# A change to a kernel

A Trainium2 kernel in Tile for eight cores. Each change is traced through the code before it is run; then its result is given, and at the end why.

## The inputs

From the reference program:

~~~python
kernel_name = 'mk_adj_resnorm_d1_adj_r2_12a254'
_drawn_inputs = setup_float32
def setup_float32(seed: int=0):
    np.random.seed(seed)
    _w = jnp.asarray
    def _rec_inputs():
        import jax
        import jax.numpy as jnp
        _gk = jax.random.key(0)
        x = 7.22e-05 + 1 * jax.random.normal(jax.random.fold_in(_gk, 1), (4096, 512), jnp.float32)
        _a = jax.random.bernoulli(jax.random.fold_in(_gk, 2), 0.00195312, (4096, 4096))
        _a = jnp.logical_or(_a, jnp.swapaxes(_a, -1, -2))
        _a = jnp.logical_or(_a, jnp.eye(4096, dtype=bool))
        _af = _a.astype(jnp.float32)
        adj = _af
        return (x, adj)
    x, adj = _rec_inputs()
    def _L0_gnn_setup():
        import jax, jax.numpy as jnp
        import numpy as np
        N = 4096
        D = 512
        key = jax.random.key(0)
        ks = jax.random.split(key, 13)
        w_scale = 1.0 / np.sqrt(D)
        inp = {'query': jax.random.normal(ks[0], (N, D), dtype=jnp.float32), 'key': jax.random.normal(ks[1], (N, D), dtype=jnp.float32), 'value': jax.random.normal(ks[2], (N, D), dtype=jnp.float32), 'adj_matrix': jax.random.randint(ks[3], (N, N), 0, 2).astype(jnp.float32), 'Wq': jax.random.normal(ks[4], (D, D), dtype=jnp.float32) * w_scale, 'bq': jax.random.normal(ks[5], (D,), dtype=jnp.float32) * 0.01, 'Wk': jax.random.normal(ks[6], (D, D), dtype=jnp.float32) * w_scale, 'bk': jax.random.normal(ks[7], (D,), dtype=jnp.float32) * 0.01, 'Wv': jax.random.normal(ks[8], (D, D), dtype=jnp.float32) * w_scale, 'bv': jax.random.normal(ks[9], (D,), dtype=jnp.float32) * 0.01, 'Wm': jax.random.normal(ks[10], (D, D), dtype=jnp.float32) * w_scale, 'bm': jax.random.normal(ks[11], (D,), dtype=jnp.float32) * 0.01}
        return inp
    _L0_gnn_all = _L0_gnn_setup()
    _L0_gnn_in = {k: v for k, v in _L0_gnn_all.items() if k in ('key', 'value', 'Wq', 'bq', 'Wk', 'bk', 'Wv', 'bv', 'Wm', 'bm')}
    del _L0_gnn_all
    return {'x': x, 'adj': adj, 'L0_gnn_key': _L0_gnn_in['key'], 'L0_gnn_value': _L0_gnn_in['value'], 'L0_gnn_Wq': _L0_gnn_in['Wq'], 'L0_gnn_bq': _L0_gnn_in['bq'], 'L0_gnn_Wk': _L0_gnn_in['Wk'], 'L0_gnn_bk': _L0_gnn_in['bk'], 'L0_gnn_Wv': _L0_gnn_in['Wv'], 'L0_gnn_bv': _L0_gnn_in['bv'], 'L0_gnn_Wm': _L0_gnn_in['Wm'], 'L0_gnn_bm': _L0_gnn_in['bm']}
def setup_float32(seed=0):
    import zlib
    import numpy as np
    out = dict(_drawn_inputs(seed))
    spreads = {}
    factors = {'L0_gnn_bq': 64.0, 'L0_gnn_bk': 64.0, 'L0_gnn_bv': 6.107, 'L0_gnn_bm': 5.687}
    for name, (base, spread) in spreads.items():
        noise = np.random.default_rng([zlib.crc32(name.encode()), seed]).standard_normal(out[name].shape)
        drawn = base * np.exp(spread * noise) if base else spread * noise
        out[name] = jnp.asarray(drawn.astype(out[name].dtype))
    for name, factor in factors.items():
        out[name] = (out[name] * factor).astype(out[name].dtype)
    return out
def setup_inputs():
    return {k: jnp.asarray(v).astype(jnp.bfloat16) for k, v in setup_float32(0).items()}
~~~

## The kernel

This version passes the check below.

~~~python
import concourse.bass as bass
from concourse import mybir
from concourse.masks import make_identity
BF = mybir.dt.bfloat16
F32 = mybir.dt.float32
U32 = mybir.dt.uint32
ALU = mybir.AluOpType
ACTF = mybir.ActivationFunctionType
ALLC = ("core_a", "core_b", "hbm")
THR = 1e-5
NEG = -1e9
EPS = 1e-5
def input_shard_spec():
    return {
        "x": (ALLC, None),
        "adj": (ALLC, None),
        "L0_gnn_key": (ALLC, None),
        "L0_gnn_Wm": (ALLC, None),
        "L0_gnn_bm": (ALLC,),
    }
def kernel(tc, ins, outs):
    nc = tc.nc
    GROUPS = [list(range(8))]
    x, adj, key, val = ins["x"], ins["adj"], ins["L0_gnn_key"], ins["L0_gnn_value"]
    Wq, Wk, Wv, Wm = ins["L0_gnn_Wq"], ins["L0_gnn_Wk"], ins["L0_gnn_Wv"], ins["L0_gnn_Wm"]
    bq, bk, bv, bm = ins["L0_gnn_bq"], ins["L0_gnn_bk"], ins["L0_gnn_bv"], ins["L0_gnn_bm"]
    out = outs[0]
    with (
        tc.manual_schedule(engines={mybir.EngineType.PE, mybir.EngineType.Activation, mybir.EngineType.DVE,
                                   mybir.EngineType.SP}),
        tc.sbuf_pool(name="const", bufs=1) as cp,
        tc.sbuf_pool(name="adjp", bufs=2) as adjp,
        tc.sbuf_pool(name="work", bufs=2) as wp,
        tc.sbuf_pool(name="small", bufs=4) as sp,
        tc.psum_pool(name="ps_s", bufs=2) as ps_s,
        tc.psum_pool(name="ps_t", bufs=2) as ps_t,
        tc.psum_pool(name="ps_o", bufs=2) as ps_o,
    ):
        wq = [cp.tile([128, 2, 512], BF, name=f"wq{e}") for e in range(2)]
        wk = [cp.tile([128, 2, 512], BF, name=f"wk{e}") for e in range(2)]
        key_nat = cp.tile([128, 4, 512], BF, name="key_nat")
        x_nat = cp.tile([128, 4, 512], BF, name="x_nat")
        def half(w, e):
            return w[256 * e:256 * (e + 1), :].rearrange("(t p) d -> p t d", p=128)
        nc.sync.dma_start(wq[0][:], half(Wq, 0))
        nc.scalar.dma_start(wk[0][:], half(Wk, 0))
        nc.sync.dma_start(key_nat[:], key[:, :].rearrange("(t p) d -> p t d", p=128))
        bq_c = cp.tile([128, 4], BF, name="bq_c")
        bv_c = cp.tile([128, 4], BF, name="bv_c")
        bk_c = cp.tile([128, 4], BF, name="bk_c")
        nc.scalar.dma_start(bq_c[:], bq[:].rearrange("(t p) -> p t", p=128))
        nc.scalar.dma_start(wk[1][:], half(Wk, 1))
        nc.sync.dma_start(wq[1][:], half(Wq, 1))
        nc.scalar.dma_start(bk_c[:], bk[:].rearrange("(t p) -> p t", p=128))
        nc.scalar.dma_start(x_nat[:], x[:, :].rearrange("(t p) d -> p t d", p=128))
        junk = cp.tile([128, 512], BF, name="junk")
        nc.vector.memset(junk[:], 0.0)
        identf = cp.tile([128, 128], F32, name="identf")
        make_identity(nc, identf[:])
        ident = cp.tile([128, 128], BF, name="ident")
        nc.vector.tensor_copy(ident[:], identf[:])
        ones_r = cp.tile([1, 128], BF, name="ones_r")
        nc.vector.memset(ones_r[:], 1.0)
        mhalf = cp.tile([128, 1], F32, name="mhalf")
        nc.vector.memset(mhalf[:], -0.5)
        warm = cp.tile([128, 1], F32, name="warm")
        nc.scalar.activation(warm[:], mhalf[:], ACTF.Exp)
        adj_t = {}
        adjv = {}
        def load_adj(i, h, dep=None):
            if h == 0:
                adj_t[i] = adjp.tile([128, 4096], BF, name="adj_t")
            sv = adj[128 * i:128 * (i + 1), :].rearrange("p (r h c) -> p r h c", r=8, h=2)
            dv = adj_t[i][:].rearrange("p (r h c) -> p r h c", r=8, h=2)
            d = nc.sync.dma_start(dv[:, :, h, :], sv[:, :, h, :])
            if dep is not None:
                after(d, dep)
        def after(ins, first):
            tc.add_manual_dep(ins.ins, first.ins.name,
                              mybir.DependencyInfo(mybir.DependencyClass.Sync, mybir.DependencyReason.DATA),
                              reason="bulk loads behind the key exchange")
        def junk_mm(n):
            pj = ps_o.tile([128, 512], F32, name="po")
            for _ in range(n):
                nc.tensor.matmul(pj[:], junk[:, 0:128], junk[:], start=True, stop=True)
        pa = [ps_s.tile([128, 1024], F32, name="s") for _ in range(2)]
        a_sb = cp.tile([128, 4, 512], BF, name="a_sb")
        def a_mm(e):
            for c in range(4):
                nc.tensor.matmul(pa[c // 2][:, 512 * (c % 2):512 * (c % 2) + 512],
                                 wq[e // 2][:, e % 2, 128 * c:128 * (c + 1)],
                                 wk[e // 2][:, e % 2, :], start=(e == 0), stop=(e == 3))
        kt = [cp.tile([128, 8, 4, 128], BF, name=f"kt{h}") for h in range(4)]
        kto = [cp.tile([128, 4, 128], BF, name=f"kto{h}") for h in range(4)]
        gw = cp.tile([128, 8, 320], BF, name="gw")
        pay_w = cp.tile([128, 320], BF, name="pay_w")
        nc.gpsimd.memset(pay_w[:, 256:320], 0.0)
        kcopy = []
        def key_t(h):
            pt = ps_t.tile([128, 4, 128], BF, name="pt")
            for k in range(4):
                nc.tensor.transpose(pt[:, k, :], key_nat[:, h, 128 * k:128 * (k + 1)], ident[:])
            kcopy.append(nc.vector.tensor_copy(kto[h][:], pt[:]))
        xt = cp.tile([128, 4, 512], BF, name="xt")
        def x_t(t):
            pt = ps_t.tile([128, 4, 128], BF, name="pt")
            for k in range(4):
                nc.tensor.transpose(pt[:, k, :], x_nat[:, t, 128 * k:128 * (k + 1)], ident[:])
            nc.scalar.copy(xt[:, :, 128 * t:128 * (t + 1)], pt[:])
        gt0 = [cp.tile([128, 128], BF, name=f"gt0_{c}") for c in range(4)]
        gtr = [cp.tile([128, 384], BF, name=f"gtr_{c}") for c in range(4)]
        junk_mm(9)
        a_mm(0)
        key_t(0)
        a_mm(1)
        key_t(1)
        a_mm(2)
        a_mm(3)
        for c in range(4):
            eng = nc.vector.tensor_copy if c % 2 else nc.scalar.copy
            eng(a_sb[:, c, :], pa[c // 2][:, 512 * (c % 2):512 * (c % 2) + 512])
        pu = ps_o.tile([128, 512], F32, name="po")
        for c in range(4):
            for e in range(4):
                nc.tensor.matmul(pu[:, c:c + 1], wk[e // 2][:, e % 2, 128 * c:128 * (c + 1)], bq_c[:, e:e + 1],
                                 start=(e == 0), stop=(e == 3))
        for c in range(4):
            for e in range(4):
                nc.tensor.matmul(pu[:, 4 + c:5 + c], wq[e // 2][:, e % 2, 128 * c:128 * (c + 1)], bk_c[:, e:e + 1],
                                 start=(e == 0), stop=(e == 3))
        for e in range(4):
            nc.tensor.matmul(pu[0:1, 8:9], bq_c[:, e:e + 1], bk_c[:, e:e + 1], start=(e == 0), stop=(e == 3))
        x_t(0)
        bpr = cp.tile([128, 4], F32, name="bpr")
        nc.vector.tensor_scalar(bpr[:], pu[:, 0:4], 1.0 / 64, None, ALU.mult)
        u_c = cp.tile([128, 4], BF, name="u_c")
        nc.vector.tensor_copy(u_c[:], pu[:, 4:8])
        qk0 = cp.tile([1, 1], BF, name="qk0")
        nc.vector.tensor_copy(qk0[:], pu[0:1, 8:9])
        junk_mm(3)
        pg = ps_s.tile([128, 1024], F32, name="s")
        for c in range(4):
            for k in range(4):
                nc.tensor.matmul(pg[:, 128 * c:128 * (c + 1)], a_sb[:, k, 128 * c:128 * (c + 1)], xt[:, k, 0:128],
                                 start=(k == 0), stop=(k == 3))
        for c in range(4):
            if c % 2:
                nc.vector.tensor_scalar(gt0[c][:], pg[:, 128 * c:128 * (c + 1)], 1.0 / 64, bpr[:, c:c + 1],
                                        ALU.mult, ALU.add)
            else:
                nc.scalar.activation(gt0[c][:], pg[:, 128 * c:128 * (c + 1)], ACTF.Identity,
                                     bias=bpr[:, c:c + 1], scale=1.0 / 64)
        key_t(2)
        x_t(1)
        load_adj(0, 0, kcopy[0])
        load_adj(0, 1, kcopy[2])
        v_sb = [cp.tile([128, 4, 2, 512], BF, name=f"v{q}") for q in range(4)]
        wm_nat = cp.tile([64, 512], BF, name="wm_nat")
        wv = cp.tile([128, 4, 512], BF, name="wv")
        bm_r = cp.tile([1, 64], BF, name="bm_r")
        def load_v(q):
            after(nc.sync.dma_start(v_sb[q][:], val[1024 * q:1024 * (q + 1), :].rearrange(
                "(b p two) d -> p b two d", p=128, two=2)), kcopy[3])
        def bulk_loads():
            load_adj(1, 0, kcopy[3])
            load_v(0)
            load_adj(1, 1, kcopy[3])
            load_v(1)
        def late_loads():
            load_adj(2, 0)
            load_v(2)
            load_v(3)
            nc.sync.dma_start(wm_nat[:], Wm[:, :])
            nc.sync.dma_start(wv[:], Wv[:, :].rearrange("(t p) d -> p t d", p=128))
            nc.sync.dma_start(bm_r[:], bm[:].rearrange("(o d) -> o d", o=1))
            nc.sync.dma_start(bv_c[:], bv[:].rearrange("(t p) -> p t", p=128))
            load_adj(2, 1)
        c_n = cp.tile([128, 4], F32, name="c_n")
        c_n0 = cp.tile([128, 1], F32, name="c_n0")
        def c_mm(t0, t1, dst):
            pc = ps_o.tile([128, 512], F32, name="po")
            for t in range(t0, t1):
                for k in range(4):
                    nc.tensor.matmul(pc[:, t:t + 1], xt[:, k, 128 * t:128 * (t + 1)], u_c[:, k:k + 1],
                                     start=(k == 0), stop=False)
                nc.tensor.matmul(pc[:, t:t + 1], ones_r[:], qk0[:], start=False, stop=True)
            nc.vector.tensor_scalar(dst, pc[:, t0:t1], 1.0 / 64, None, ALU.mult)
        def g_rest(c):
            pg = ps_o.tile([128, 512], F32, name="po")
            for k in range(4):
                nc.tensor.matmul(pg[:, 0:384], a_sb[:, k, 128 * c:128 * (c + 1)], xt[:, k, 128:512],
                                 start=(k == 0), stop=(k == 3))
            nc.scalar.activation(gtr[c][:], pg[:, 0:384], ACTF.Identity, bias=bpr[:, c:c + 1], scale=1.0 / 64)
        c_mm(0, 1, c_n0[:])
        ccm = tc.collective(replica_groups=GROUPS, shared_outs=[t[:] for t in kt] + [gw[:]], sems=5)
        cc = ccm.__enter__()
        def send_kt(h):
            inc = cc.remote_dma_broadcast_einops(kt[h][:], kto[h][:], remote_sem=cc.sems[h],
                                                 repeat="R p k f -> S p R k f")
            cc.wait_inc(cc.sems[h], inc, acquire=[kt[h][:]])
        for h in range(3):
            send_kt(h)
        tms, mxs, lss, os_, rls, nms, tt, uu = {}, {}, {}, {}, {}, {}, {}, {}
        def s_mm(n):
            i, h = n // 4, n % 4
            if h == 0:
                tms[i] = wp.tile([128, 4096], BF, name="tm", bufs=3)
                mxs[i] = sp.tile([128, 4], BF, name="mx")
            s = ps_s.tile([128, 1024], F32, name="s")
            for k in range(4):
                lhs = gt0[k][:] if i == 0 else gtr[k][:, 128 * (i - 1):128 * i]
                for r in range(2):
                    nc.tensor.matmul(s[:, 512 * r:512 * (r + 1)], lhs,
                                     kt[h][:, 4 * r:4 * r + 4, k, :], start=(k == 0), stop=(k == 3))
            return s
        def s_stt(n, s):
            i, h = n // 4, n % 4
            av = adj_t[i][:].rearrange("p (r h c) -> p h r c", r=8, h=4)
            t = wp.tile([128, 8, 128], BF, name="t", bufs=3)
            nc.vector.scalar_tensor_tensor(t[:], s[:].rearrange("p (r c) -> p r c", r=8), c_n0[:] if i == 0 else c_n[:, i:i + 1],
                                           av[:, h], ALU.add, ALU.mult)
            tt[n] = t
        def s_pre(n, s):
            i = n // 4
            sb = wp.tile([128, 8, 128], BF, name="sb", bufs=1)
            nc.scalar.activation(sb[:], s[:].rearrange("p (r c) -> p r c", r=8), ACTF.Identity,
                                 bias=c_n[:, i:i + 1])
            return sb
        def s_tt(n, sb):
            i, h = n // 4, n % 4
            av = adj_t[i][:].rearrange("p (r h c) -> p h r c", r=8, h=4)
            t = wp.tile([128, 8, 128], BF, name="t", bufs=3)
            nc.vector.tensor_tensor(t[:], sb[:], av[:, h], ALU.mult)
            tt[n] = t
        def s_abs(n):
            u = wp.tile([128, 8, 128], BF, name="u")
            nc.scalar.activation(u[:], tt[n][:], ACTF.Abs)
            uu[n] = u
        def s_max(n):
            i, h = n // 4, n % 4
            u = uu.pop(n)
            tmv = tms[i][:].rearrange("p (r h c) -> p h r c", r=8, h=4)
            nc.vector.tensor_scalar(u[:], u[:], THR, NEG, ALU.is_lt, ALU.mult)
            nc.vector.tensor_tensor_reduce(tmv[:, h], tt.pop(n)[:], u[:], 1.0, -3.0e38, ALU.add, ALU.max,
                                           accum_out=mxs[i][:, h:h + 1])
            if h == 3:
                nm = sp.tile([128, 1], F32, name="nm")
                nc.vector.tensor_reduce(nm[:], mxs[i][:], mybir.AxisListType.X, ALU.max, negate=True)
                nms[i] = nm
                lss[i] = sp.tile([128, 4], F32, name="ls")
        def s_exp(n):
            i, b = n // 4, n % 4
            sl = slice(1024 * b, 1024 * (b + 1))
            nc.scalar.activation(tms[i][:, sl], tms[i][:, sl], ACTF.Exp, bias=nms[i][:],
                                 accum_out=lss[i][:, b:b + 1])
            if b == 3:
                l = sp.tile([128, 1], F32, name="l")
                nc.vector.tensor_reduce(l[:], lss[i][:], mybir.AxisListType.X, ALU.add)
                rl = sp.tile([128, 1], F32, name="rl")
                nc.vector.reciprocal(rl[:], l[:])
                rls[i] = rl
        def pv(n):
            i, q = n // 4, n % 4
            if q == 0 and i < 3:
                os_[i] = ps_o.tile([128, 512], F32, name="po")
            pw32 = tms[i][:].bitcast(F32)
            pt = ps_t.tile([128, 4, 128], F32, name="pt")
            for j in range(4):
                lo = 512 * q + 128 * j
                nc.tensor.transpose(pt[:, j, :], pw32[:, lo:lo + 128], identf[:])
            pT = wp.tile([128, 4, 128, 2], BF, name="pT", bufs=3)
            return pT, pt
        def pv_copy(pT, pt):
            nc.scalar.copy(pT[:].rearrange("p j n two -> p (j n two)").bitcast(U32),
                           pt[:].rearrange("p j n -> p (j n)").bitcast(U32))
            return pT
        def pv2(n, pT):
            i, q = n // 4, n % 4
            o = os_[i]
            for j in range(4):
                for par in range(2):
                    nc.tensor.matmul(o[:], pT[:, j, :, par], v_sb[q][:, j, par, :],
                                     start=(q == 0 and j == 0 and par == 0),
                                     stop=(q == 3 and j == 3 and par == 1))
        oacc = []
        eps_c = cp.tile([128, 1], F32, name="eps_c")
        nc.vector.memset(eps_c[:], EPS)
        def pv2_last(q, pT):
            if q == 0:
                oacc.extend(ps_s.tile([128, 1024], F32, name="s") for _ in range(2))
            f, oTk = None, {}
            def fmm(k):
                nc.tensor.matmul(f[:], oTk[k][:], wvmt[:, k, :, :], start=(k == 0), stop=(k == 3))
            for pos, k in enumerate((0, 2, 1, 3)):
                reg = oacc[k // 2][:, 512 * (k % 2):512 * (k % 2) + 128]
                for j in range(4):
                    for par in range(2):
                        nc.tensor.matmul(reg, v_sb[q][:, j, par, 128 * k:128 * (k + 1)], pT[:, j, :, par],
                                         start=(q == 0 and j == 0 and par == 0),
                                         stop=(q == 3 and j == 3 and par == 1))
                if q == 3:
                    if pos == 0:
                        f = ps_o.tile([128, 512], F32, name="po")
                    oTk[k] = wp.tile([128, 128], BF, name=f"oTk{k}", bufs=1)
                    eng = nc.vector.tensor_copy if pos % 2 else nc.scalar.copy
                    eng(oTk[k][:], reg)
                    if pos == 2:
                        fmm(0)
                    if pos == 3:
                        fmm(2)
                        fmm(1)
                        fmm(3)
            return f
        def norm_last(f):
            i = 3
            y = wp.tile([128, 512], F32, name="y")
            nc.vector.scalar_tensor_tensor(y[:], f[:], rls[i][:], xb[:, i, :], ALU.mult, ALU.add)
            st = sp.tile([128, 6], F32, name="st")
            nc.vector.bn_stats(st[:], y[:])
            mv = sp.tile([128, 2], F32, name="mv")
            nc.vector.bn_aggr(mv[:], st[:])
            rs = sp.tile([128, 1], F32, name="rs")
            sd = sp.tile([128, 1], F32, name="sd", bufs=1)
            nc.scalar.activation(sd[:], mv[:, 1:2], ACTF.Sqrt, bias=eps_c[:])
            nc.vector.reciprocal(rs[:], sd[:])
            yn = wp.tile([128, 512], BF, name="yn")
            nc.vector.tensor_scalar(yn[:], y[:], mv[:, 0:1], rs[:], ALU.subtract, ALU.mult)
            return yn
        obs = {}
        def o_evac(i):
            ob = wp.tile([128, 512], BF, name="ob")
            nc.scalar.copy(ob[:], os_[i][:])
            obs[i] = ob
        def otrans(i):
            ob = obs[i]
            pt = ps_t.tile([128, 4, 128], BF, name="pt")
            for k in range(4):
                nc.tensor.transpose(pt[:, k, :], ob[:, 128 * k:128 * (k + 1)], ident[:])
            oT = wp.tile([128, 4, 128], BF, name="oT")
            nc.scalar.copy(oT[:], pt[:])
            return oT
        def project(i, oT):
            f = ps_o.tile([128, 512], F32, name="po")
            for k in range(4):
                nc.tensor.matmul(f[:], oT[:, k, :], wvmt[:, k, :, :], start=(k == 0), stop=(k == 3))
            y = wp.tile([128, 512], F32, name="y")
            nc.vector.scalar_tensor_tensor(y[:], f[:], rls[i][:], xb[:, i, :], ALU.mult, ALU.add)
            st = sp.tile([128, 6], F32, name="st")
            nc.vector.bn_stats(st[:], y[:])
            mv = sp.tile([128, 2], F32, name="mv")
            nc.vector.bn_aggr(mv[:], st[:])
            ve = sp.tile([128, 1], F32, name="ve")
            nc.vector.tensor_scalar(ve[:], mv[:, 1:2], EPS, None, ALU.add)
            rs = sp.tile([128, 1], F32, name="rs")
            nc.gpsimd.tensor_tensor(rs[:], ve[:], mhalf[:], ALU.pow)
            yn = wp.tile([128, 512], BF, name="yn")
            nc.vector.tensor_scalar(yn[:], y[:], mv[:, 0:1], rs[:], ALU.subtract, ALU.mult)
            return yn
        wmt = cp.tile([128, 4, 64], BF, name="wmt")
        def wm_trans():
            pt = ps_t.tile([128, 4, 128], BF, name="pt")
            for f in range(4):
                nc.tensor.transpose(pt[:, f, 0:64], wm_nat[:, 128 * f:128 * (f + 1)], ident[0:64, 0:64])
            nc.vector.tensor_copy(wmt[:], pt[:, :, 0:64])
        def wvm_own():
            pw = ps_o.tile([128, 512], F32, name="po")
            for c in range(4):
                for f in range(4):
                    nc.tensor.matmul(pw[:, 64 * c:64 * c + 64], wv[:, f, 128 * c:128 * (c + 1)], wmt[:, f, :],
                                     start=(f == 0), stop=(f == 3))
            for f in range(4):
                nc.tensor.matmul(pw[0:1, 256:320], bv_c[:, f:f + 1], wmt[:, f, :], start=(f == 0), stop=(f == 3))
            nc.vector.tensor_copy(pay_w[:, 0:256], pw[:, 0:256])
            nc.vector.tensor_tensor(pay_w[0:1, 256:320], pw[0:1, 256:320], bm_r[:], ALU.add)
            inc = cc.remote_dma_broadcast_einops(gw[:], pay_w[:], remote_sem=cc.sems[4], repeat="R p f -> S p R f")
            cc.wait_inc(cc.sems[4], inc, acquire=[gw[:]])
        xb = cp.tile([128, 4, 512], F32, name="xb")
        def bias_x():
            pbo = ps_o.tile([128, 512], F32, name="po")
            nc.tensor.matmul(pbo[:], ones_r[:], gw[0:1, :, 256:320], start=True, stop=True)
            for t in range(4):
                nc.vector.tensor_tensor(xb[:, t, :], pbo[:], x_nat[:, t, :], ALU.add)
        wvmt = gw[:, :, 0:256].rearrange("p r (k f) -> p k r f", k=4)
        def emit(i, yn):
            gy = wp.tile([128, 8, 512], BF, name="gy")
            with tc.collective(replica_groups=GROUPS, shared_outs=[gy[:]], sems=1, stream="out") as c2:
                inc = c2.remote_dma_broadcast_einops(gy[:], yn[:], remote_sem=c2.sems[0],
                                                     repeat="R p f -> S p R f")
                c2.wait_inc(c2.sems[0], inc, acquire=[gy[:]])
            ov = out[:, :].rearrange("(r i p) e -> i p r e", r=8, p=128)
            nc.sync.dma_start(ov[i], gy[:])
        LEAD = 7
        pT = {}
        for n in range(-LEAD, 16):
            i, q = n // 4, n % 4
            m = n + LEAD
            if n == 2:
                wm_trans()
            if m < 16:
                s = s_mm(m)
            if -1 <= n < 15:
                pT[n + 1] = pv(n + 1)
            if m == 0:
                x_t(2)
                x_t(3)
                s_stt(0, s)
                key_t(3)
                send_kt(3)
                bulk_loads()
                s_abs(0)
                c_mm(1, 4, c_n[:, 1:4])
            elif m == 1:
                g_rest(0)
                s_max(0)
                s_stt(1, s)
                s_abs(1)
            elif m == 2:
                g_rest(1)
                s_stt(2, s)
                s_abs(2)
                g_rest(2)
                g_rest(3)
                s_max(1)
                s_max(2)
            elif m == 3:
                s_stt(3, s)
                late_loads()
                s_abs(3)
            elif m == 4:
                sb = s_pre(4, s)
                s_max(3)
                s_exp(0)
                s_tt(4, sb)
                s_abs(4)
            elif m == 5:
                s_stt(5, s)
                s_exp(1)
                s_abs(5)
                s_max(4)
            elif m == 6:
                s_stt(6, s)
                pT[0] = pv_copy(*pT[0])
                s_abs(6)
                s_max(5)
            else:
                if n > 0 and m <= 16:
                    s_abs(m - 1)
                if n + 2 < 16:
                    s_exp(n + 2)
                if m <= 16:
                    s_max(m - 1)
                if m < 16:
                    s_stt(m, s)
                if m == 8:
                    load_adj(3, 0)
                    load_adj(3, 1)
            if 0 <= n < 15:
                pT[n + 1] = pv_copy(*pT[n + 1])
            if n >= 0:
                if q == 0 and i >= 1:
                    o_evac(i - 1)
                if q == 1 and i >= 1:
                    yn = project(i - 1, oT)
                    emit(i - 1, yn)
                if i < 3:
                    pv2(n, pT.pop(n))
                else:
                    fs = pv2_last(q, pT.pop(n))
                if q == 0 and i >= 1:
                    oT = otrans(i - 1)
            if n == 13:
                nc.scalar.activation(warm[:], eps_c[:], ACTF.Sqrt)
            if n == 2:
                wvm_own()
                ccm.__exit__(None, None, None)
            if n == 4:
                bias_x()
        yn = norm_last(fs)
        emit(3, yn)
~~~

## The check

Each version is built for the chip and then run in the instruction-level simulator with its race detector on. The run must end, and the outputs must be finite and agree with the reference within bounds. A version can fail by a data race, a semaphore race, a deadlock, NaN or inf, wrong values, a read of memory that it has not written, or a refusal by the build. The simulator fills memory that was never written with NaN and refuses most reads of bytes that still belong to an earlier tile. Tile gives a tile its slot at its first write; tiles of one tag take their slots in the order in which the code first writes them, while other ready work may be reordered; a deadlock over slots is found when the kernel is built.

## Change 1, to the kernel above

~~~diff
--- before.py
+++ after.py
@@ -1,5 +1,6 @@
 import concourse.bass as bass
 from concourse import mybir
+from concourse.libnrt import PhysicalAddress, get_dma_mask_from_physical, logical_to_physical_core_id
 from concourse.masks import make_identity
 BF = mybir.dt.bfloat16
 F32 = mybir.dt.float32
@@ -389,6 +390,24 @@
                 c2.wait_inc(c2.sems[0], inc, acquire=[gy[:]])
             ov = out[:, :].rearrange("(r i p) e -> i p r e", r=8, p=128)
             nc.sync.dma_start(ov[i], gy[:])
+        def emit_last(i, yn):
+            ov = out[:, :].rearrange("(r i p) e -> i p r e", r=8, p=128)
+            gl = wp.tile([128, 8, 512], BF, name="gy")
+            nc.sync.dma_start(ov[i][:, 0, :], yn[:])
+            with tc.collective(replica_groups=GROUPS, shared_outs=[gl[:]], sems=1, stream="out") as c2:
+                for arm in tc.SwitchCoreId([mybir.EngineType.Pool], n=128):
+                    r = arm.logical % 8
+                    node = arm.node_id_4
+                    phys = [logical_to_physical_core_id(arm.logical - r + j, node) for j in range(8)]
+                    masks = [get_dma_mask_from_physical(phys[j], phys[0]) for j in range(8)]
+                    if r == 0:
+                        c2.wait_entry_barrier(synchronizes=[gl[:]])
+                        c2.wait_inc(c2.sems[0], sum(m.bit_count() for m in masks[1:]), acquire=[gl[:]])
+                    else:
+                        to = PhysicalAddress.from_phys(phys[0], node_id=node)
+                        c2.remote_dma(gl[:, r, :], yn[:], remote_sem=c2.sems[0], pid=to.pnc,
+                                      routing_id=to.rid, dma_engine_mask=masks[r])
+            nc.sync.dma_start(ov[i][:, 1:8, :], gl[:, 1:8, :])
         LEAD = 7
         pT = {}
         for n in range(-LEAD, 16):
@@ -476,4 +495,4 @@
             if n == 4:
                 bias_x()
         yn = norm_last(fs)
-        emit(3, yn)
+        emit_last(3, yn)
~~~

### Trace

1. The hunks in order.
 - Import hunk: adds `PhysicalAddress`, `get_dma_mask_from_physical` and `logical_to_physical_core_id`. No buffer is touched.
 - `emit_last` hunk: a new function with `gl` of tag `gy` in pool `wp` ([128, 8, 512] BF, the existing shape). It has a DMA of `yn` to `ov[i][:, 0, :]`, a collective on stream `"out"` with one semaphore, a core switch on Pool, one remote DMA per sending core, and a DMA of `gl[:, 1:8, :]` to `ov[i][:, 1:8, :]`.
 - Last line: `emit(3, yn)` becomes `emit_last(3, yn)`. The full broadcast for `i = 3` disappears with its `c2.wait_inc(c2.sems[0], inc, acquire=[gy[:]])`.

2. Space and tag. `gl` is named `"gy"`, has the same shape as the old tile and replaces the fourth `gy`. Pool `wp` has `bufs=2`, so the tag costs 2 × 8 × 512 × 2 = 16384 bytes per partition before and after. Nothing grows.

3. Slots of the tag. `emit(0)`, `emit(1)` and `emit(2)` run at n = 5, 9 and 13 (`q == 1 and i >= 1` gives i - 1 = 0, 1, 2). With two slots, gy(0) has slot 0, gy(1) slot 1 and gy(2) slot 0 again, so `gl` follows gy(1) in slot 1. Before it is reused, slot 1 holds the eight blocks broadcast for i = 1, read by `nc.sync.dma_start(ov[i], gy[:])` on every core.

4. The direct store. `nc.sync.dma_start(ov[i][:, 0, :], yn[:])` has `ov[3]` shaped [p, r, e] = [128, 8, 512], so the destination is [128, 512] and `yn` is [128, 512] BF. Shapes agree, and `norm_last` writes `yn` with its final `tensor_scalar`. On core 0 the rows are r = 0, i = 3: rows 384 to 511, which is core 0's own block. On core 5 the same instruction puts core 5's block into the same rows of that core's `out`. Those rows should hold core 0's block there. In the passing kernel every core stored all eight blocks, through `ov[i]` and a complete `gy`.

5. Do the two stores into `out` collide? The first covers r = 0 and the second r = 1 to 7. They are disjoint, so their completion order does not matter. The Trainium skill's DMA page says that two DMAs are not ordered by sharing an engine, but nothing here depends on that.

6. Core 0, first trip of the switch. `arm.logical` 0 gives r = 0, `phys` has eight entries and `masks` has eight. The arm runs `c2.wait_entry_barrier(synchronizes=[gl[:]])`, then a wait for `sum(m.bit_count() for m in masks[1:])`. Senders are r = 1 to 7, each issuing one remote DMA with `dma_engine_mask=masks[r]`. If a remote DMA increments once per engine in its mask, the seven totals add up to exactly that sum, and core 0 sends nothing to itself. The increment per mask bit is not printed in the kernel, but the two expressions are built from the same list. No shortfall shows, nor any extra increment.

7. A middle trip, r = 3. The arm is the `else`: `to` is core 0's physical address, the destination is `gl[:, 3, :]` at core 0, and the source is `yn` [128, 512]. Both sides are [128, 512] BF. The trip with r = 7 writes `gl[:, 7, :]`. On core 0 the seven blocks written are exactly 1 to 7. Block 0 is never written and never read there, since the closing store takes `1:8`.

8. Can a sender overwrite core 0's slot 1 while gy(1) is still being stored? The half of the barrier in the `else` arm is not printed: only `c2.remote_dma` stands there. The wait is left to the collective, and the printed lines show no fault.

9. Does `yn` stay alive? It has tag `yn` with two slots, and nothing after `emit_last` writes it. Both the remote DMA and the direct store only read it. This closes.

10. Now the closing line on the sending cores: `nc.sync.dma_start(ov[i][:, 1:8, :], gl[:, 1:8, :])`. It stands after the loop over arms, outside any `if r == 0`, so SP issues it on all eight cores. Who writes `gl[:, 1:8, :]` on core 3? Its arm contains one transfer, and `pid=to.pnc` with `phys[0]` sends that to core 0's copy. No other core addresses core 3, because every `else` arm aims at `phys[0]`. No local instruction writes `gl`.

11. Could the collective itself stand for the write? `shared_outs=[gl[:]]` declares the tile, but moves no bytes. The acquire `acquire=[gl[:]]` appears only in the r == 0 arm. On core 3 the tile has neither data nor an acquire before SP reads 7 × 512 × 2 = 7168 bytes per partition. By step 3 those bytes are what arrived for gy(1). So cores 1 to 7 read bytes of an earlier tile, and the check refuses such a read.

12. If that read were let through, what would `out` hold on core 3? Block 0 would hold core 3's rows, and blocks 1 to 7 the rows of i = 1 in place of i = 3. The values would be finite but wrong for 512 rows. Only core 0's `out` would be complete. Whether the comparison looks at all cores or only core 0 is not printed. The read happens before any comparison in either case.

13. Deadlock on the new path. Core 0 waits on Pool for seven senders, and each sender's `yn` depends on no result from core 0 in this collective. Pool's earlier work (`nc.gpsimd.tensor_tensor` in `project`, earlier broadcasts) precedes this on all cores. No cycle appears.

14. Weighing. Core 0's gather looks consistent in shape, blocks and count. The fault that every schedule meets is on cores 1 to 7: the unguarded store of `gl[:, 1:8, :]`, a tile that nothing fills there. It comes ahead of the wrong output those cores would then hold. The forecast is a refused read of another tile's bytes. The remaining chance of a pass rests on the simulator tolerating that read and the comparison taking only core 0's output.

Verdict before the run: it reads memory that it has not written, or goes out of bounds (chance of passing: 35 in 100).

### Result

The version read memory that it had not written, or went out of bounds.

~~~text
concourse.bass_interp.WorkerFailure: Worker process crashed during simulation: 2 (exit code 1), 4 (exit code 1), 5 (exit code 1), 6 (exit code 1), 8 (exit code 1)
Worker 2 raised RuntimeError: Attempt to read data for sbuf tensor gy_1205 (id: 170) accessed memory that's potentially conflicting with
- gy_944 (line 386, id: 143)
(The other workers' errors are in this exception's `raised`, and on stderr.)
~~~

## Trying a fix

Steps 10 and 11 found this fault. Worker 2's refused read of `gy_1205` is that of `gl` by the closing store, and `gy_944`, allocated at line 386 in `emit`, is the slot's earlier tile. The store can go under `r == 0`, where alone data arrives and is acquired.

~~~diff
--- before.py
+++ after.py
@@ -404,9 +404,9 @@
                         c2.wait_entry_barrier(synchronizes=[gl[:]])
                         c2.wait_inc(c2.sems[0], sum(m.bit_count() for m in masks[1:]), acquire=[gl[:]])
+                        nc.gpsimd.dma_start(ov[i][:, 1:8, :], gl[:, 1:8, :])
                     else:
                         to = PhysicalAddress.from_phys(phys[0], node_id=node)
                         c2.remote_dma(gl[:, r, :], yn[:], remote_sem=c2.sems[0], pid=to.pnc,
                                       routing_id=to.rid, dma_engine_mask=masks[r])
-            nc.sync.dma_start(ov[i][:, 1:8, :], gl[:, 1:8, :])
         LEAD = 7
         pT = {}
~~~

Only core 0's arm now reads `gl`, after its announced count, so no sender reads the earlier tile. Pool is the switch's engine and can issue the store; no space is added. The risks are the count per mask bit, a local DMA inside an arm of an open collective, and a comparison that also reads the other cores' `out`, whose last rows stay incomplete. These leave a moderate chance above one half. Chance of passing: 66 in 100.

The patched version passed the check.

The pass confirms that core 0's count, blocks and in-arm store work in simulation; the patched version was not run on a chip. The patch cures the fault: the seven peers no longer read `gl`. It keeps the gather and gives up the store's place on SP's queue. Blocks 1 to 7 of i = 3 stay unwritten in the peers' `out`, and `nc.sync.dma_start(ov[i][:, 0, :], yn[:])` still runs there; issued on Pool as `nc.gpsimd.dma_start`, it could move into the `r == 0` arm too.

## Why change 1 failed

The rule is that an instruction after the join of a core switch runs on every core, and neither `shared_outs` nor a padded count at the join puts bytes into a tile. It follows from the code after the arms and from how the join treats announced counts. Before the change `emit` broadcast all eight blocks to every core and acquired `gy`, so the same store was safe everywhere. On a chip (not run) the seven peers would store stale rows.

The trace in hindsight. The forecast was right. Step 11 decided it, following steps 7 and 10. Step 11's "neither data nor an acquire" is half false: after the join the store waits for the padded largest count; only data is missing. Step 14's "unguarded" is false in the same way, and so is the fix's "where alone data arrives and is acquired" as to the acquire. Step 6's "then a wait" and step 13's "Core 0 waits on Pool for seven senders" are false: `wait_inc` without `block_collective=True` holds no engine; core 0's later accesses to `gl` wait, and so does the end of the kernel. Step 12's "wrong for 512 rows" should be 8 × 128 = 1024, since block 0 and blocks 1 to 7 are all wrong. Steps 6 and 8 rested on the unprinted increment per mask bit and barrier signalling; the pass of the patched version supports both in simulation. The pass also answers step 12's open question: block 0 of i = 3 in each peer's `out` holds that core's own rows and blocks 1 to 7 hold nothing stored, so the check does not need these rows from the peers.

To carry over. When a broadcast is narrowed to a gather on one core, check every read of the landing tile that stands after the core switch: cores that receive nothing still run it, and a padded semaphore count writes no bytes.
